# A change to a kernel

A Trainium2 kernel in raw Bass. Each change is traced through the code before it is run; then its result is given, and at the end why.

## The inputs

The reference program's inputs, by name, type and shape:

~~~text
L0_attn_x: float32 [2, 1024, 128]
L0_attn_q_w: float32 [128, 128]
L0_attn_q_b: float32 [128]
L0_attn_k_w: float32 [128, 128]
L0_attn_k_b: float32 [128]
L0_attn_v_w: float32 [128, 128]
L0_attn_v_b: float32 [128]
L0_attn_out_w: float32 [128, 128]
L0_attn_out_b: float32 [128]
L0_attn_proj: float32 [32, 8]
L0_attn_gamma: float32 [128]
L0_attn_beta: float32 [128]
L0_ffn_norm_w: float32 [128]
L0_ffn_wq: float32 [128, 2048]
L0_ffn_keys: float32 [8, 32, 2, 128]
L0_ffn_expert_down: float32 [1024, 128]
L0_ffn_expert_up: float32 [1024, 128]
L1_attn_Wq: float32 [128, 128]
L1_attn_Wk: float32 [128, 128]
L1_attn_Wv: float32 [128, 128]
L1_attn_Wo: float32 [128, 128]
L1_ffn_gate_w: float32 [15, 128]
L1_ffn_fc1_w: float32 [15, 256, 128]
L1_ffn_fc1_b: float32 [15, 256]
L1_ffn_geglu_mult: float32 [15, 128]
L1_ffn_fc2_w: float32 [15, 128, 128]
L1_ffn_fc2_b: float32 [15, 128]
L1_ffn_s_fc1_w: float32 [512, 128]
L1_ffn_s_fc1_b: float32 [512]
L1_ffn_s_geglu_mult: float32 [256]
L1_ffn_s_fc2_w: float32 [128, 256]
L1_ffn_s_fc2_b: float32 [128]
L2_attn_Wq: float32 [2, 128, 128]
L2_attn_Wk: float32 [128, 128]
L2_attn_Wv: float32 [128, 128]
L2_attn_Wo: float32 [128, 256]
L2_ffn_router_weight: float32 [32, 128]
L2_ffn_e_score_bias: float32 [32]
L2_ffn_gate_up_proj: float32 [32, 128, 128]
L2_ffn_down_proj: float32 [32, 128, 64]
L2_ffn_shared_gate_w: float32 [128, 128]
L2_ffn_shared_up_w: float32 [128, 128]
L2_ffn_shared_down_w: float32 [128, 128]
L3_attn_Wq: float32 [128, 1024]
L3_attn_Wk: float32 [128, 1024]
L3_attn_Wv: float32 [128, 1024]
L3_attn_Wg: float32 [128, 1024]
L3_attn_Wa: float32 [128, 16]
L3_attn_ba: float32 [16]
L3_attn_Wo: float32 [1024, 128]
L3_attn_gn_w: float32 [1024]
L3_attn_gn_b: float32 [1024]
L3_ffn_w_gate: float32 [352, 128]
L3_ffn_w_up: float32 [352, 128]
L3_ffn_w_down: float32 [128, 352]
~~~

## The kernel

This version passes the check below. Parts that the changes do not touch are left out, as marked.

~~~python
from contextlib import ExitStack
from itertools import zip_longest
import numpy as np
import concourse.bass as bass
from concourse import mybir
FP32 = mybir.dt.float32
FP32R = mybir.dt.float32r
BF16 = mybir.dt.bfloat16
I32 = mybir.dt.int32
ALU = mybir.AluOpType
ACT = mybir.ActivationFunctionType
AX = mybir.AxisListType
P = 128
B = 2
T = 1024
NT = B * T // P
CT = T // P
# ... lines 18 to 44 left out
    dg_cols dg_rows dg_rows_act dg_rows_dve dg_v dg_v_act dg_v_dve dg_rest
    dh_w_high dh_w_low dh_proj dh_half dh_qk dh_query_decay dh_scaled dh_k_tok dh_k_tok_out dh_decayed_v dh_scores
    dh_exponents dh_exp dh_weighted dh_state dh_states dh_o dh_o_out
    do_loaded do_wg_high do_wg_low do_moments do_means do_var do_std do_gates_ps do_gates do_gated do_out do_added
""")
# ... lines 50 to 56 stand in the diff
    xnT_copied
    stored
"""
class Signal:
    def __init__(self, sem):
        self.sem = sem
        self.base = 1
    def at(self, n):
        return self.base + n
    def passed(self, n):
        self.base += n
class Core:
    def __init__(self, nc, ctx):
        self.nc, self.ctx = nc, ctx
# ... lines 71 to 74 left out
        for names in self.signals:
            signal = Signal(ctx.enter_context(nc.semaphore("__or__".join(names))))
# ... lines 77 to 84 left out
        self.ident = self.keep("ident", [P, P])
# ... lines 86 to 89 left out
        self.banks = ctx.enter_context(nc.psum_tensor("bank", [P, 8, 512], FP32))
        self.bank = [self.banks[:, i, :] for i in range(8)]
    def keep(self, name, shape, dt=FP32):
        return self.ctx.enter_context(self.nc.sbuf_tensor(name, shape, dt))
    def scratch(self, ctx, name, shape, dt=FP32):
        self.names += 1
        return ctx.enter_context(self.nc.sbuf_tensor(f"{name}_{self.names}", shape, dt))
    def counter(self, name):
        return self.counters[name]
def constants(k, x_dram, load=None):
    nc = k.nc
    x_in = k.counter("x_in")
    x_in.base = 0
    with nc.Block() as block:
        @block.sync
        def _(sp):
            sp.dma_start(k.x[:], x_dram.rearrange("b (c p) d -> p (b c) d", p=P)).then_inc(x_in.sem, 16)
            if load is not None:
                load(sp)
            sp.wait_ge(x_in.sem, x_in.at(16))
        @block.scalar
        def _(act):
            for i, c in enumerate(k.counters[names[0]] for names in k.signals):
                if i % 2 and c is not x_in:
                    act.sem_inc(c.sem, 1)
        @block.vector
        def _(dve):
            for i, c in enumerate(k.counters[names[0]] for names in k.signals):
                if i % 2 == 0 and c is not x_in:
                    dve.sem_inc(c.sem, 1)
        @block.gpsimd
        def _(pool):
            nc.gpsimd.memset(k.ones[:], 1.0)
            nc.gpsimd.drain()
            nc.gpsimd.affine_select(k.ident[:], k.ones[:], pattern=[[1, P]], base=0, channel_multiplier=-1,
                                    compare_op=ALU.is_equal, fill=0.0)
            nc.gpsimd.affine_select(k.causal[:], k.ones[:], pattern=[[1, P]], base=0, channel_multiplier=-1,
                                    compare_op=ALU.is_ge, fill=0.0)
# ... lines 128 to 136 left out
class Norm:
    ACT_TILE = GT - 1
    def __init__(self, k, ctx, rms_eps=None):
# ... lines 140 to 169 left out
    def vector(self, dve):
        k, nc, mv, rstd = self.k, self.k.nc, self.k.mv, self.rstd
        self.moments(dve)
        for t in range(NT):
            if t % GT == self.ACT_TILE:
                continue
            nc.vector.tensor_scalar(k.xn[:, t, :], k.x[:, t, :], mv[:, t, 0:1], rstd[:, t:t + 1],
                                    ALU.subtract, ALU.mult).then_inc(self.xn_ready.sem, 1)
# ... lines 178 to 194 left out
    def scales(self, act):
        k, nc = self.k, self.k.nc
        self.roots_of(act)
        for t in range(self.ACT_TILE, NT, GT):
            nc.scalar.activation(k.xn[:, t, :], k.x[:, t, :], ACT.Identity, bias=self.shift[:, t:t + 1],
                                 scale=self.rstd[:, t:t + 1]).then_inc(self.xn_ready_act.sem, 1)
    def copy_turned(self, act, g):
        k = self.k
        act.wait_ge(self.transposed.sem, self.transposed.at(g + 1))
        k.nc.scalar.copy(k.xnT[:, g * 512:(g + 1) * 512], k.bank[g][:]).then_inc(self.copied.sem, 1)
    def passed(self, turn=True, act=NG, dve=NT - NG):
        self.var_ready.passed(self.roots)
        self.std_ready.passed(self.roots)
        self.affine.passed(1)
        self.xn_ready.passed(dve)
        self.xn_ready_act.passed(act)
        self.transposed.passed(NG * turn)
        self.copied.passed(NG * turn)
# ... lines 213 to 216 left out
        block = ctx.enter_context(nc.Block())
        @block.sync
        def _(sp):
            if load is not None:
                load(sp)
        @block.vector
        def _(dve):
            n.vector(dve)
        @block.tensor
        def _(pe):
            if turn:
                n.tensor(pe)
        @block.scalar
        def _(act):
            n.scales(act)
            for g in range(NG if turn else 0):
                n.copy_turned(act, g)
    n.passed(turn)
PK_H, PK_K, PK_TOP = 8, 32, 16
# ... lines 236 to 245 left out
PK_UNDER = 1.0 - 2.0 ** -21
PK_PAIRS = PK_H // 2
class ProductKeys:
    def __init__(self, k, ctx, x_dram, wqT, keysT, downT, up, norm_w):
        nc = k.nc
        self.simw = k.scratch(ctx, "pk_simw", [P, 2 * PK_H * PK_K])
        self.down = k.scratch(ctx, "pk_down", [P, PK_E])
        self.up = k.scratch(ctx, "pk_up", [P, PK_E // P, P])
        self.pick = k.scratch(ctx, "pk_pick", [P, PK_K, PK_K], FP32R)
        loaded, folded, scaled = k.counter("loaded"), k.counter("pk_folded"), k.counter("pk_scaled")
        self.normed = n_ = Norm(k, ctx, RMS_EPS)
        with ExitStack() as inner:
# ... lines 258 to 260 left out
            def load(sp):
# ... lines 262 to 264 left out
                sp.dma_start(self.down[:], downT).then_inc(loaded.sem, 16)
                sp.dma_start(self.up[:], up.rearrange("(c p) d -> p c d", p=P)).then_inc(loaded.sem, 16)
# ... lines 267 to 269 left out
            def _(act):
                n_.scales(act)
            @block.gpsimd
            def _(pool):
                pool.wait_ge(n_.affine.sem, n_.affine.at(1))
                for at in range(0, P, PK_K):
                    rows = slice(at, at + PK_K)
                    own = k.ident[rows, rows].unsqueeze(1 + (at // PK_K + 1) % 2).to_broadcast([PK_K, PK_K, PK_K])
                    nc.gpsimd.tensor_tensor(self.pick[rows, :, :], own, own, ALU.mult)
            @block.tensor
            def _(pe):
                pe.wait_ge(loaded.sem, loaded.at(80))
                for h in range(2 * PK_H):
                    ins = nc.tensor.matmul(k.bank[0][:, h * PK_K:(h + 1) * PK_K], wq[:, h, :], keys[:, h, :],
                                           start=True, stop=True)
                ins.then_inc(folded.sem, 1)
            @block.vector
            def _(dve):
                n_.vector(dve)
                dve.wait_ge(loaded.sem, loaded.at(80))
                nc.vector.tensor_scalar(self.down[:], self.down[:], nw[:, 0:1], None, ALU.mult)
                dve.wait_ge(folded.sem, folded.at(1))
                nc.vector.tensor_scalar(self.simw[:], k.bank[0][:], nw[:, 0:1], None,
                                        ALU.mult).then_inc(scaled.sem, 1)
# ... lines 294 to 296 left out
def product_key_ffn(k, pk, load=None):
# ... lines 298 to 309 left out
    with ExitStack() as ctx:
# ... lines 311 to 315 left out
        both = k.scratch(ctx, "pk_sim_both", [P, 2, PK_H, P], FP32R)
# ... lines 317 to 328 left out
        block = ctx.enter_context(nc.Block())
        @block.sync
        def _(sp):
            if load is not None:
                load(sp)
# ... lines 334 to 337 left out
        def _(pool):
            def split_low(i):
                pool.wait_ge(sim_high.sem, sim_high.at(i + 1))
                nc.gpsimd.tensor_tensor(parts2[:, i % 2, :, 1, :], sims2[:, i % 2].rearrange("p h a k -> p h (a k)"),
                                        parts2[:, i % 2, :, 0, :].bitcast(FP32), ALU.subtract).then_inc(sim_low.sem, 1)
# ... lines 343 to 351 left out
            def add_candidates(i):
                sims, best, cand = sims2[:, i % 2], best2[:, i % 2], cand2[:, i % 2]
                pool.wait_ge(best_ready.sem, best_ready.at(i + 1))
                nc.gpsimd.tensor_tensor(not_best2[:, i % 2], sims[:, :, 1, :], best[:, :, 1, 0:1].to_broadcast([P, PK_H, PK_K]),
                                        ALU.subtract).then_inc(below.sem, 1)
# ... lines 357 to 404 left out
        def _(pe):
# ... lines 406 to 415 left out
            def turn(i, e):
                to = (low_ps, high_ps)[e]
                if e == 0:
                    pe.wait_ge(sim_low.sem, sim_low.at(i + 1))
                    if i >= 3:
                        pe.wait_ge(product_out.sem, product_out.at(i - 2))
                elif 1 <= i < NT - 1:
                    pe.wait_ge(sim_high.sem, sim_high.at(i + 2))
                elif i == NT - 1:
                    pe.wait_ge(gelu.sem, gelu.at(2 * (i - 1)))
                for j in range(HEADS):
                    ins = nc.tensor.transpose(to[:, j * P:(j + 1) * P],
                                              parts2[:, i % 2, HEADS * e + j, :, :].rearrange("p s k -> p (s k)").bitcast(FP32),
                                              k.ident[:])
                ins.then_inc(sim_t.sem, 1)
# ... lines 431 to 528 left out
        def _(act):
            def read_sims(i):
                act.wait_ge(sim.sem, sim.at(i + 1))
                nc.scalar.copy(sims2[:, i % 2].rearrange("p h a k -> p (h a k)"), high_ps).then_inc(sim_out.sem, 1)
                nc.scalar.copy(parts2[:, i % 2, :, 0, :],
                               high_ps.rearrange("p (h n) -> p h n", h=PK_H)).then_inc(sim_high.sem, 1)
            def read_turned(i, e):
                act.wait_ge(sim_t.sem, sim_t.at(2 * i + e + 1))
                nc.scalar.copy(both[:, i % 2, heads_of(e), :].rearrange("p h n -> p (h n)"),
                               (low_ps, high_ps)[e]).then_inc(sim_t_out.sem, 1)
# ... lines 539 to 554 left out
            def read_least(i, e):
                act.wait_ge(rest_found.sem, rest_found.at(2 * i + e + 1))
                nc.scalar.activation(least2[:, i % 2, heads_of(e)], top[:, heads_of(e), PK_TOP - 1], ACT.Relu,
                                     scale=PK_UNDER).then_inc(least_ready.sem, 1)
# ... lines 559 to 739 left out
class ExpertInputs:
    def __init__(self, k, ctx, m, raw, units_dram, gate_dram, key_bias_dram=None, down_bias_dram=None):
# ... lines 742 to 747 left out
        self.loaded = k.counter("loaded_" + m.tag)
# ... lines 749 to 751 left out
    def load(self, sp):
# ... lines 753 to 777 left out
def experts_ffn(k, ew, load_next=None):
    nc, m, new = k.nc, ew.m, not ew.ready
    ew.ready = True
# ... lines 781 to 783 left out
    E, C, U = m.experts, m.columns, m.units
# ... lines 785 to 791 left out
     rounded, hidden, down, down_out, turned, added, stored) = [k.counter(n) for n in names]
# ... lines 793 to 805 left out
    with ExitStack() as ctx:
# ... lines 807 to 818 left out
        block = ctx.enter_context(nc.Block())
# ... lines 820 to 825 left out
        over = lambda a, n: a.unsqueeze(2).to_broadcast([P, n, E])
        product_of = lambda i: hid[:, i, :] if i < AHEAD else prod_ps[i % 2]
        @block.sync
        def _(sp):
            def store_comb(g):
                sp.wait_ge(comb_out.sem, comb_out.at(g + 1))
                sp.dma_start(k.comb_dram[0:C, group_of(g)], comb_rows[0:C, g % 2, :]).then_inc(stored.sem, 16)
            def spread_comb(i):
                g, u = divmod(i, U)
                if u == 0:
                    sp.wait_ge(stored.sem, stored.at(16 * (g + 1)))
                if i >= COMB_SLOTS:
                    sp.wait_ge(weighted.sem, weighted.at(i - COMB_SLOTS + 1))
                for h in range(m.halves):
                    rows = slice(h * P // m.halves, (h + 1) * P // m.halves)
                    c = u * m.halves + h
                    sp.dma_start(comb[rows, i % COMB_SLOTS, :], k.comb_dram[c:c + 1, group_of(g)]
                                 .to_broadcast([P // m.halves, 512])).then_inc(comb_in[i % COMB_SLOTS].sem, 16)
            store_comb(0)
            for i in range(ALL):
                if i in STORE:
                    store_comb(STORE[i])
                spread_comb(i)
                if i == U // 2 and load_next is not None:
                    load_next(sp)
        @block.gpsimd
        def _(pool):
            def leave_low(u):
                pool.wait_ge(w_high.sem, w_high.at(u + 1))
                nc.gpsimd.tensor_tensor(low[:, u, :], raw[:, u, 0:3 * P], high[:, u, :].bitcast(FP32),
                                        ALU.subtract).then_inc(w_low_pool.sem, 1)
            def split_hidden(i):
                pool.wait_ge(rounded.sem, rounded.at(i + 1))
                nc.gpsimd.tensor_tensor(hid_low[:, i % HB, :], hid[:, i % HB, :], hid_high[:, i % HB, :].bitcast(FP32),
                                        ALU.subtract).then_inc(hidden.sem, 1)
            nc.gpsimd.memset(tok[:], 0.0).then_inc(cleared.sem, 1)
            EARLY = POOL_UNITS // 2
            if new:
                for u in range(EARLY):
                    leave_low(u)
            for i in range(ALL):
                if new and EARLY + i < POOL_UNITS:
                    leave_low(EARLY + i)
                split_hidden(i)
# ... lines 870 to 969 left out
        def _(act):
            def normalise(t):
                nc.scalar.activation(k.xn[:, t, :], k.x[:, t, :], ACT.Identity, bias=shift[:, t:t + 1],
                                     scale=rstd[:, t:t + 1]).then_inc(xn_ready_act.sem, 1)
# ... lines 974 to 1208 left out
def favor_attention(k, a):
# ... lines 1210 to 1219 left out
    with ExitStack() as ctx:
# ... lines 1221 to 1237 left out
        rows = ((vb, "fv_vb"), (ob, "fv_ob"), (gamma, "fv_gamma"), (beta, "fv_beta"))
        n_loads = 16 * (len(loads) + len(rows))
        block = ctx.enter_context(nc.Block())
        bank = k.bank
# ... lines 1242 to 1248 left out
        turned = lambda n: n - n // CT
# ... lines 1250 to 1253 left out
        def _(sp):
            for to, name in loads:
                sp.dma_start(to[:], a[name]).then_inc(loaded.sem, 16)
            for to, name in rows:
                sp.dma_start(to[:], a[name].to_broadcast([P, P])).then_inc(loaded.sem, 16)
        @block.gpsimd
        def _(pool):
# ... lines 1261 to 1285 left out
            nc.gpsimd.memset(val[:, :, :, D:D + 1], 1.0).then_inc(set_up.sem, 1)
# ... lines 1287 to 1300 left out
        def _(pe):
# ... lines 1302 to 1323 left out
            def turn_keys(n):
                pe.wait_ge(features.sem, features.at(2 * (n // GT) + 2))
                if n >= 1:
                    pe.wait_ge(k_tok_out.sem, k_tok_out.at(turned(n)))
# ... lines 1328 to 1342 left out
            def add_past(n):
                pe.wait_ge(state_new.sem, state_new.at(turned(n)))
# ... lines 1345 to 1381 left out
            def turn_attention(n):
                pe.wait_ge(attn.sem, attn.at(n + 1))
                nc.tensor.transpose(tok_ps[:, 0:P], at_tok[:].rearrange("p h d -> p (h d)"), k.ident[:]).then_inc(attn_t.sem, 1)
# ... lines 1385 to 1399 left out
            pe.wait_ge(set_up.sem, set_up.at(1))
# ... lines 1401 to 1420 left out
        def _(act):
# ... lines 1422 to 1427 left out
            def read_keys(n):
                act.wait_ge(k_tok.sem, k_tok.at(turned(n) + 1))
                nc.scalar.copy(ktok[:, n % 2, :], key_ps[:]).then_inc(k_tok_out.sem, 1)
            def read_sums(n):
                act.wait_ge(sums.sem, sums.at(n + 1))
                nc.scalar.copy(sums_sb[:], sum_ps[:]).then_inc(sums_out.sem, 1)
            def read_attention(n):
                act.wait_ge(attn_t.sem, attn_t.at(n + 1))
                nc.scalar.copy(at_T[:], tok_ps[:, 0:P]).then_inc(attn_t_out.sem, 1)
# ... lines 1437 to 1442 left out
            act.wait_ge(set_up.sem, set_up.at(1))
# ... lines 1444 to 1459 left out
        def _(dve):
# ... lines 1461 to 1478 left out
            def renew_state(n):
                dve.wait_ge(state_ps.sem, state_ps.at(turned(n) + 1))
# ... lines 1481 to 1505 left out
            def invert(i):
                dve.wait_ge(std_ready.sem, std_ready.at(i + 1))
                nc.vector.reciprocal(rstd[:, BEGINS[i]:ENDS[i]], std[:, BEGINS[i]:ENDS[i]]).then_inc(rstd_ready.sem, 1)
# ... lines 1509 to 1520 left out
            dve.wait_ge(set_up.sem, set_up.at(1))
# ... lines 1522 to 1575 left out
def position_attention(k, a):
    nc = k.nc
    names = ("loaded", "po_tile", "po_qkv", "po_qkv_out", "po_attn", "po_attn_t", "po_attn_t_out", "po_out", "po_added")
    loaded, tile_in, qkv, qkv_out, attn, attn_t, attn_t_out, out, added = [k.counter(n) for n in names]
    H, D = PO_H, PO_D
    with ExitStack() as ctx:
# ... lines 1582 to 1589 left out
        def load(sp):
# ... lines 1591 to 1593 left out
        norm(k, load=load)
        block = ctx.enter_context(nc.Block())
        bank = k.bank
# ... lines 1597 to 1599 left out
        def _(pool):
            with pool.Fori(0, CT // 2) as j:
                pool.wait_ge(qkv.sem, qkv.at(2 * j))
                for odd in range(2):
                    for b in range(B):
                        ins = nc.gpsimd.tensor_copy(xt[:, odd, b, :], k.xnT[:, bass.ts(b * CT + 2 * j + odd, P)])
                    ins.then_inc(tile_in.sem, 1)
# ... lines 1607 to 1635 left out
        def _(act):
            def read(c, odd):
                act.wait_ge(qkv.sem, qkv.at(c + 1))
                if not isinstance(c, int) or c >= 2:
                    act.wait_ge(attn.sem, attn.at(c - 1))
                for b in range(B):
                    nc.scalar.activation(qk[:, odd, b, :], qkv_ps[odd][b][:, 0:2 * P], ACT.Relu)
                    ins = nc.scalar.copy(v[:, odd, b, :], qkv_ps[odd][b][:, 2 * P:3 * P])
                ins.then_inc(qkv_out.sem, 1)
            def read_turned(c):
                act.wait_ge(attn_t.sem, attn_t.at(c + 1))
                nc.scalar.copy(at_T[:].rearrange("p b d -> p (b d)"), turn_ps[:, 0:B * P]).then_inc(attn_t_out.sem, 1)
            read(0, 0)
            with act.Fori(0, CT // 2 - 1) as j:
                for odd in range(2):
                    read(2 * j + odd + 1, 1 - odd)
                    read_turned(2 * j + odd)
            read(CT - 1, 1)
            read_turned(CT - 2)
            read_turned(CT - 1)
# ... lines 1656 to 1697 left out
            attend(CT - 1, 1)
            add(CT - 2)
            add(CT - 1)
    loaded.passed(48)
    for sig in (tile_in, qkv, qkv_out, attn, attn_t, attn_t_out, out, added):
# ... lines 1703 to 1709 stand in the diff
             "ro_out", "ro_added")
    (loaded, set_up, x_in, proj, turned, v_ps, v_out, scores, maxed, exped, probs_t, low_out, high_out, summed, normed,
     out_t, out_t_out, out, added) = [k.counter(n) for n in names]
    H, R = RO_H, RO_H + 1
    SCALE = float(P) ** -0.5
    with ExitStack() as ctx:
        s = lambda name, shape, dt=FP32: k.scratch(ctx, "ro_" + name, shape, dt)
# ... lines 1717 to 1719 left out
        zeros = s("zeros", [P, P])
        xb = s("xb", [P, T])
        rot, part = s("rot", [P, R, T]), s("part", [P, 2, 512])
        v = s("v", [P, CT, P])
        probs, probsT = s("probs", [P, 2, T]), s("probs_t", [P, 2, CT, P])
# ... lines 1725 to 1730 stand in the diff
        norm(k, load=load)
        block = ctx.enter_context(nc.Block())
        bank = k.bank
        U = CT * H
        halves = lambda qt: [(i, min((qt + 1) * P - i * 512, 512)) for i in range(2) if (qt + 1) * P > i * 512]
# ... lines 1736 to 1741 stand in the diff
            nc.gpsimd.affine_select(mask16[:], zeros[:], pattern=[[-1, P]], base=0, channel_multiplier=1,
                                    compare_op=ALU.is_ge, fill=-BIG).then_inc(set_up.sem, 1)
# ... lines 1744 to 1749 stand in the diff
            pe.wait_ge(set_up.sem, set_up.at(1))
            with pe.Fori(0, B) as b:
                pe.wait_ge(added.sem, added.at(CT * b))
                n = 0
                for half in range(2):
                    for r in range(R):
                        if n >= 3:
                            pe.wait_ge(turned.sem, turned.at(2 * R * b + n - 2))
# ... lines 1758 to 1767 left out
                def score(u):
                    qt, h = divmod(u, H)
                    if u < 2:
                        pe.wait_ge(turned.sem, turned.at(2 * R * (b + 1)))
# ... lines 1772 to 1783 left out
                def turn(u):
                    qt, h = divmod(u, H)
                    pe.wait_ge(exped.sem, exped.at(U * b + u + 1))
                    pe.wait_ge(low_out.sem, low_out.at(U * b + u))
                    for i, width in halves(qt):
                        if i:
                            pe.wait_ge(high_out.sem, high_out.at(HIGH * b + u - HIGH))
                        for c in range(width // P):
                            ins = nc.tensor.transpose(bank[4 + i][:, c * P:(c + 1) * P],
                                                      probs[:, u % 2, i * 512 + c * P:i * 512 + (c + 1) * P], k.ident[:])
                    ins.then_inc(probs_t.sem, 1)
# ... lines 1795 to 1806 left out
                def turn_out(qt):
                    pe.wait_ge(normed.sem, normed.at(U * b + H * (qt + 1)))
                    pe.wait_ge(added.sem, added.at(CT * b + qt))
                    for hh in range(H):
                        ins = nc.tensor.transpose(bank[7][:, hh * P:(hh + 1) * P], o_tok[:, hh, :], k.ident[:])
# ... lines 1812 to 1818 left out
                for u in range(U + 4):
                    if u < U:
                        score(u)
                    if u >= 3 and (u - 3) % H == H - 1:
                        turn_out((u - 3) // H)
                    if 2 <= u <= U + 1:
                        weigh(u - 2)
                    if u >= 3 and (u - 3) % H == H - 1:
# ... lines 1827 to 1832 stand in the diff
                act.wait_ge(v_ps.sem, v_ps.at(b + 1))
                act.wait_ge(summed.sem, summed.at(U * b))
                for i in range(2):
                    ins = nc.scalar.copy(v[:, 4 * i:4 * i + 4, :].rearrange("p c d -> p (c d)"), bank[6 + i][:])
                ins.then_inc(v_out.sem, 1)
                def exponentiate(u):
# ... lines 1839 to 1842 left out
                    for i, width in halves(qt):
                        ins = nc.scalar.activation(probs[:, u % 2, i * 512:i * 512 + width], bank[2 * (u % 2) + i][:, 0:width],
                                                   ACT.Exp, bias=nmx[:, u % 2:u % 2 + 1], scale=SCALE,
                                                   accum_out=sums[:, u % 4, i:i + 1])
                    ins.then_inc(exped.sem, 1)
                def read_high(u):
# ... lines 1849 to 1852 left out
                    nc.scalar.copy(probsT[:, u % 2, 4:4 + width // P, :].rearrange("p c d -> p (c d)"),
                                   bank[5][:, 0:width]).then_inc(high_out.sem, 1)
                for u in range(U + 4):
                    if u >= 3 and (u - 3) % H == H - 1:
                        act.wait_ge(out_t.sem, out_t.at(CT * b + (u - 3) // H + 1))
                        nc.scalar.copy(o_T[:], bank[7][:, 0:H * P]).then_inc(out_t_out.sem, 1)
                    if u < U:
# ... lines 1860 to 1867 stand in the diff
                for half in range(2):
                    cols = slice(half * 512, (half + 1) * 512)
                    for r in range(R):
                        dve.wait_ge(proj.sem, proj.at(2 * R * b + n + 1))
                        if n == 0:
                            dve.wait_ge(scores.sem, scores.at(U * b))
                        nc.vector.tensor_tensor(part[:, 0, :], bank[2 * (n % 3)][:], cos[:, cols], ALU.mult)
                        nc.vector.tensor_tensor(part[:, 1, :], bank[2 * (n % 3) + 1][:], sin[:, cols], ALU.mult)
                        nc.vector.drain()
                        nc.vector.tensor_tensor(rot[:, r, cols], part[:, 0, :], part[:, 1, :],
                                                ALU.add).then_inc(turned.sem, 1)
# ... lines 1879 to 1894 left out
                def read_low(u):
# ... lines 1896 to 1905 left out
                    nc.vector.reciprocal(rec[:, u % 4:u % 4 + 1], sums[:, u % 4, 0:1])
# ... lines 1907 to 1916 left out
                for u in range(U + 4):
                    if u < U:
                        row_max(u)
                    if 2 <= u <= U + 1:
                        normalise(u - 2)
                    if 1 <= u <= U:
                        read_low(u - 1)
# ... lines 1924 to 1929 stand in the diff
        sig.passed(B)
    for sig in (proj, turned):
        sig.passed(B * 2 * R)
    for sig in (scores, maxed, exped, probs_t, low_out, summed, normed):
        sig.passed(B * U)
# ... lines 1935 to 1937 left out
F4_I = 352
F4_BLOCK = 16
F4_MAX = 6.0
F4_SCALE_MIN = 1e-12
F4_EXPONENT = 0x7F800000
F4_ROUND = 1.5 * 2.0 ** 22
F4_TIES_DOWN = 1.0 - 2.0 ** -22
F4_CHUNKS = [(0, P), (P, P), (2 * P, F4_I - 2 * P)]
class Fp4Scratch:
    def __init__(self, k, ctx, n):
        s = lambda name, m, dt=FP32: k.scratch(ctx, "f4_" + name, [P, m], dt)
        self.scale, self.inv = s("scale", n // F4_BLOCK), s("inv", n // F4_BLOCK)
        self.near, self.step, self.n = s("near", n), s("step", n, I32), n
def blocked(t):
    return t.rearrange("p (b e) -> p b e", e=F4_BLOCK)
def over(scale):
    return scale.unsqueeze(2).to_broadcast([P, scale.shape[1], F4_BLOCK])
def fp4_round_up(nc, f, x):
    scale, inv, near, step = f.scale[:], f.inv[:], f.near[:], f.step[:]
    nc.vector.tensor_reduce(scale, blocked(x), axis=AX.X, op=ALU.max, apply_absolute_value=True)
# ... lines 1958 to 1970 left out
    return nc.vector.tensor_tensor(near, near, step.bitcast(FP32), ALU.add)
def fp4(nc, f, x, out):
    fp4_round_up(nc, f, x)
    nc.vector.drain()
    nc.vector.tensor_tensor(f.near[:], f.near[:], f.step[:].bitcast(FP32), ALU.subtract)
    nc.vector.drain()
    return nc.vector.tensor_tensor(blocked(out), blocked(f.near[:]), over(f.scale[:]), ALU.mult)
class Fp4Weights:
    def __init__(self, k, ctx, a):
        nc = k.nc
        self.up = k.scratch(ctx, "f4_up", [P, 2, F4_I])
        self.down = k.scratch(ctx, "f4_down", [P, 3, P])
        self.rows = k.scratch(ctx, "f4_rows", [P, 2, 3, P])
        self.cols = k.scratch(ctx, "f4_cols", [P, F4_I])
        self.k, self.dram, self.loaded = k, a, k.counter("f4_loaded")
    def load(self, sp):
        for i, name in enumerate(("f4_gate", "f4_upw")):
# ... lines 1988 to 2028 stand in the diff
             "f4_h_rounded", "f4_last", "f4_h_t", "f4_h_t_out", "f4_out", "f4_added")
    (x_up, x_rounded, x_t, x_copied, products, gated, hidden, h_up, h_rounded, last_rounded, h_t, h_t_out, out, added) = [
        k.counter(n) for n in names]
    S = 2
    NS = NT // S
    W = S * F4_I
    GW = GT * P
    ON_DVE = GT - 1
    with ExitStack() as ctx:
        s = lambda name, shape: k.scratch(ctx, "f4_" + name, shape)
        n_ = Norm(k, ctx)
        f_x = [Fp4Scratch(k, ctx, GW) for _ in range(2)]
        f_h = [Fp4Scratch(k, ctx, W) for _ in range(2)]
        sg, h, hq = s("sg", [P, S, F4_I]), s("h", [P, S, F4_I]), s("hq", [P, 2, S, F4_I])
        hT = s("ht", [P, S, 3, P])
        unused = s("unused", [P, 1])
        block = ctx.enter_context(nc.Block())
        bank = k.bank
# ... lines 2047 to 2049 left out
        def _(pool):
            def round_x(g):
                f = f_x[g % 2]
                pool.wait_ge(x_up.sem, x_up.at(g + 1))
                nc.gpsimd.tensor_tensor(f.near[:], f.near[:], f.step[:].bitcast(FP32), ALU.subtract)
                nc.gpsimd.drain()
                nc.gpsimd.tensor_tensor(blocked(x_of(g)), blocked(f.near[:]), over(f.scale[:]),
                                        ALU.mult).then_inc(x_rounded.sem, 1)
            def round_hidden(i):
                f = f_h[i % 2]
                pool.wait_ge(h_up.sem, h_up.at(i + 1))
                nc.gpsimd.tensor_tensor(f.near[:], f.near[:], f.step[:].bitcast(FP32), ALU.subtract)
                nc.gpsimd.drain()
                if i >= 2:
                    pool.wait_ge(h_t.sem, h_t.at(i - 1))
                nc.gpsimd.tensor_tensor(blocked(hq_of(i)), blocked(f.near[:]), over(f.scale[:]),
                                        ALU.mult).then_inc(h_rounded.sem, 1)
            for g in range(3):
                round_x(g)
            for i in range(NS - 1):
                round_hidden(i)
                if i == 1:
                    round_x(3)
# ... lines 2073 to 2124 left out
        def _(act):
            def copy_x(g):
                act.wait_ge(x_t.sem, x_t.at(g + 1))
                nc.scalar.copy(k.xnT[:, g * GW:(g + 1) * GW], bank[7][:]).then_inc(x_copied.sem, 1)
            def gate(i):
                for j in range(S):
# ... lines 2131 to 2133 left out
                    nc.scalar.activation(sg[:, j, :], bank[j][:, 0:F4_I], ACT.Silu).then_inc(gated.sem, 1)
            def read_turned(i):
                act.wait_ge(h_t.sem, h_t.at(i + 1))
                if i >= 1:
                    act.wait_ge(out.sem, out.at(i))
                n = F4_CHUNKS[2][1]
                for j in range(S):
                    nc.scalar.copy(hT[:, j, 0:2, :].rearrange("p c d -> p (c d)"), bank[4 + j][:, 0:2 * P])
                    nc.scalar.copy(hT[0:n, j, 2, :], bank[4 + j][0:n, 2 * P:3 * P]).then_inc(h_t_out.sem, 1)
            n_.roots_of(act)
            for t in range(ON_DVE, NT):
                nc.scalar.activation(k.xn[:, t, :], k.x[:, t, :], ACT.Identity, bias=n_.shift[:, t:t + 1],
                                     scale=n_.rstd[:, t:t + 1]).then_inc(n_.xn_ready_act.sem, 1)
# ... lines 2147 to 2204 left out
    n_.passed(turn=False, act=NT - ON_DVE, dve=0)
# ... lines 2206 to 2228 left out
def decay_heads(k, a, x_parts, values, stats):
    nc = k.nc
    D, NP, H = DE_D, DE_PAIRS, DE_H
# ... lines 2232 to 2248 left out
    with ExitStack() as ctx:
# ... lines 2250 to 2257 left out
        cols = s("cols", [P, NT, P])
        rows = s("rows", [P, NT * P], FP32R)
# ... lines 2260 to 2273 left out
        scale, shift = s("scale", [P, NP, B]), s("shift", [P, NP, B])
# ... lines 2275 to 2281 left out
        block = ctx.enter_context(nc.Block())
        bank = k.bank
# ... lines 2284 to 2286 left out
        flat = lambda t: t[:].rearrange("p t h -> p (t h)")
# ... lines 2288 to 2290 left out
        def _(sp):
            sp.dma_start(wa[:], a["de_wa"]).then_inc(loaded.sem, 16)
            sp.dma_start(ba[:], a["de_ba"].to_broadcast([P, H])).then_inc(loaded.sem, 16)
            sp.dma_start(wv[:], a["de_wv"]).then_inc(loaded.sem, 16)
            sp.dma_start(w[:], a["de_w"]).then_inc(qk_loaded.sem, 16)
            sp.wait_ge(rows_ps.sem, rows_ps.at(NG))
            sp.dma_start(wg, a["de_wg"]).then_inc(out_loaded.sem, 16)
            sp.dma_start(wo, a["de_wo"].rearrange("(c p) d -> p c d", p=P)).then_inc(out_loaded.sem, 16)
            sp.dma_start(gn_w, a["de_gn_w"]).then_inc(out_loaded.sem, 16)
            sp.dma_start(gn_b, a["de_gn_b"]).then_inc(out_loaded.sem, 16)
            sp.dma_start(mean_w, a["de_mean"]).then_inc(out_loaded.sem, 16)
        @block.gpsimd
        def _(pool):
# ... lines 2304 to 2306 left out
            nc.gpsimd.affine_select(mask16[:].rearrange("p (g n) -> p g n", g=GT),
                                    cols[:, 0:GT, :], pattern=[[0, GT], [1, P]], base=0,
                                    channel_multiplier=-1, compare_op=ALU.is_ge, fill=-BIG).then_inc(tables.sem, 1)
            pool.wait_ge(wv_high_ready.sem, wv_high_ready.at(1))
            nc.gpsimd.tensor_tensor(wv_low[:], wv[:], wv_high[:].bitcast(FP32), ALU.subtract).then_inc(wv_low_ready.sem, 1)
# ... lines 2312 to 2314 left out
            def split_weights(p):
                pool.wait_ge(w_high_ready.sem, w_high_ready.at(p + 1))
                nc.gpsimd.tensor_tensor(w_low[:, p % 2, :], w[:, p, :], w_high[:, p % 2, :].bitcast(FP32),
                                        ALU.subtract).then_inc(w_low_ready.sem, 1)
# ... lines 2319 to 2336 left out
            nc.gpsimd.tensor_tensor(wv_low[:], wg, wv_high[:].bitcast(FP32), ALU.subtract).then_inc(wg_low_ready.sem, 1)
        @block.tensor
        def _(pe):
# ... lines 2340 to 2375 left out
            def project_query(n):
# ... lines 2377 to 2379 left out
                if n >= 1:
                    pe.wait_ge(scaled.sem, scaled.at(n))
# ... lines 2382 to 2394 left out
            def spread_query_decay(n):
                p, q, g = place(n)
                pe.wait_ge(qk_ready.sem, qk_ready.at(2 * n + 1))
                nc.tensor.matmul(query_ps[:], pick_queries[:, 2 * p:2 * p + 2, :].rearrange("p h d -> p (h d)"),
                                 rows[:, g * 512:(g + 1) * 512], start=True, stop=True).then_inc(query_decay.sem, 1)
# ... lines 2400 to 2429 left out
            def attend(n):
# ... lines 2431 to 2433 left out
                pe.wait_ge(scaled.sem, scaled.at(n + 1))
# ... lines 2435 to 2481 left out
            for n in range(NU):
# ... lines 2483 to 2491 left out
                if n + 1 == NU:
                    pe.wait_ge(wg_low_ready.sem, wg_low_ready.at(1))
                    pe.wait_ge(scaled.sem, scaled.at(NU))
# ... lines 2495 to 2512 left out
        def _(act):
# ... lines 2514 to 2518 left out
            def round_weights(p):
                if p >= 2:
                    act.wait_ge(proj.sem, proj.at(2 * NG * (p - 1)))
                nc.scalar.copy(w_high[:, p % 2, :], w[:, p, :]).then_inc(w_high_ready.sem, 1)
            def tanh_half(n):
                for i, ps in enumerate((query_ps, key_ps)):
                    act.wait_ge(proj.sem, proj.at(2 * n + i + 1))
                    nc.scalar.activation(th[:, i, :], ps[:], ACT.Tanh, scale=0.5).then_inc(half.sem, 1)
            def read_keys(n):
# ... lines 2528 to 2530 left out
                nc.scalar.copy(ktok[:], key_ps[:]).then_inc(k_tok_out.sem, 1)
# ... lines 2532 to 2542 left out
            def read_attention(n):
                p, q, g = place(n)
                act.wait_ge(o_ps_ready.sem, o_ps_ready.at(n + 1))
                nc.scalar.copy(values[:, p, g * 512:(g + 1) * 512], o_ps[:]).then_inc(o_out.sem, 1)
            def open_gates(m):
# ... lines 2548 to 2550 left out
                nc.scalar.activation(sg[:, m % AHEAD, :], gates_banks[m % AHEAD][:], ACT.Tanh, scale=0.5).then_inc(gates.sem, 1)
            n_.scales(act)
            act.wait_ge(loaded.sem, loaded.at(48))
            nc.scalar.copy(wv_high[:], wv[:]).then_inc(wv_high_ready.sem, 1)
            for g in range(NG):
                act.wait_ge(n_.transposed.sem, n_.transposed.at(g + 1))
                nc.scalar.copy(x_parts[0][:, g * 512:(g + 1) * 512], bank[g][:]).then_inc(x_high.sem, 1)
# ... lines 2558 to 2566 left out
            nc.scalar.activation(flat(expcum), flat(ncum), ACT.Exp, scale=-1.0).then_inc(decays.sem, 1)
            act.wait_ge(diff.sem, diff.at(2))
            nc.scalar.activation(flat(rest), flat(rest), ACT.Exp).then_inc(rest_ready.sem, 1)
# ... lines 2570 to 2578 left out
            for m in range(10, 2 * NT, 2):
                read_values(m)
                if m in (24, 26):
                    i = (m - 24) // 2
                    act.wait_ge(rows_ps.sem, rows_ps.at(i + 1))
                    nc.scalar.copy(rows[:, i * 512:(i + 1) * 512], bank[i][:]).then_inc(rows_act.sem, 1)
            tanh_half(0)
            read_keys(0)
            for n in range(NU):
# ... lines 2588 to 2596 left out
                if n == NU - NG:
                    act.wait_ge(out_loaded.sem, out_loaded.at(80))
                    nc.scalar.copy(wv_high[:], wg).then_inc(wg_high_ready.sem, 1)
# ... lines 2600 to 2607 left out
            nc.scalar.activation(std[:], var[:], ACT.Sqrt, scale=4.0).then_inc(std_ready.sem, 1)
# ... lines 2609 to 2611 left out
        def _(dve):
# ... lines 2613 to 2623 left out
            def scale_queries(n):
                dve.wait_ge(query_decay.sem, query_decay.at(n + 1))
                nc.vector.tensor_tensor(qs[:, n % 3, :], qf[:, n % 2, :], query_ps[:], ALU.mult).then_inc(scaled.sem, 1)
# ... lines 2627 to 2697 left out
            for g in range(NG):
# ... lines 2699 to 2701 left out
                nc.vector.tensor_tensor(x_parts[1][:, part], bank[g][:], x_parts[0][:, part].bitcast(FP32),
                                        ALU.subtract).then_inc(x_low.sem, 1)
# ... lines 2704 to 2715 left out
            nc.vector.scalar_tensor_tensor(la[:], z[:], -1.0, ln[:], op0=ALU.mult, op1=ALU.subtract).then_inc(alpha_ready.sem, 1)
# ... lines 2717 to 2719 left out
            nc.vector.tensor_scalar_mul(flat(ncum), gate_bank[:, 0:NT * H], -1.0).then_inc(diff.sem, 1)
# ... lines 2721 to 2723 left out
            nc.vector.tensor_tensor(flat(rest), gate_bank[:, NT * H:2 * NT * H], flat(ncum), ALU.add).then_inc(diff.sem, 1)
            nc.vector.tensor_tensor(cols[:, :, CUM_LOW].bitcast(FP32R), by_tile(gate_bank[:, 0:NT * H]),
                                    cols[:, :, CUM_HIGH], ALU.subtract).then_inc(diff.sem, 1)
# ... lines 2727 to 2731 left out
            nc.vector.tensor_tensor(cols[:, :, DEC_LOW].bitcast(FP32R), expcum[:], cols[:, :, DEC_HIGH],
                                    ALU.subtract).then_inc(cols_ready.sem, 1)
            dve.wait_ge(decays.sem, decays.at(2))
            nc.vector.memset(state_bank[:], 0.0).then_inc(tables.sem, 1)
            for m in range(13, 2 * NT, 2):
                read_values(m)
                if m in (25, 27):
                    i = 2 + (m - 25) // 2
                    dve.wait_ge(rows_ps.sem, rows_ps.at(i + 1))
                    nc.vector.tensor_copy(rows[:, i * 512:(i + 1) * 512], bank[i][:]).then_inc(rows_dve.sem, 1)
# ... lines 2742 to 2788 left out
def program(nc, a, out):
    with ExitStack() as ctx:
        k = Core(nc, ctx)
        f4 = Fp4Weights(k, ctx, a)
        with ExitStack() as outer:
            raw = k.scratch(outer, "raw", [P, max(GEGLU.units, SWIGLU.units), max(GEGLU.width, SWIGLU.width)])
            geglu = ExpertInputs(k, outer, GEGLU, raw, a["geglu_units"], a["geglu_gate"], None, a["geglu_down_bias"])
            swiglu = ExpertInputs(k, outer, SWIGLU, raw, a["swiglu_units"], a["swiglu_gate"], a["swiglu_key_bias"])
            with ExitStack() as inner:
                pk = ProductKeys(k, inner, a["x_in"], a["pk_wqT"], a["pk_keysT"], a["pk_downT"], a["pk_up"], a["pk_norm_w"])
                product_key_ffn(k, pk, geglu.load)
                favor_attention(k, a)
                product_key_ffn(k, pk)
            with ExitStack() as inner:
                ew = ExpertWeights(k, inner, geglu)
                experts_ffn(k, ew)
                position_attention(k, a)
# ... lines 2806 to 2815 stand in the diff
        store(k, out)
def store(k, out):
    nc = k.nc
    stored = k.counter("stored")
    with nc.Block() as block:
        @block.sync
        def _(sp):
            sp.dma_start(out.rearrange("b (c p) d -> p (b c) d", p=P), k.x[:]).then_inc(stored.sem, 16)
            sp.wait_ge(stored.sem, stored.at(16))
def lay_out(inputs):
# ... lines 2826 to 2837 left out
    mult = np.concatenate([f["L1_ffn_geglu_mult"], f["L1_ffn_s_geglu_mult"].reshape(2, P)])
# ... lines 2839 to 2846 left out
    up = np.concatenate([gu[:, :, 1].reshape(16, P, P), f["L2_ffn_shared_up_w"][None]])
# ... lines 2848 to 2895 left out
~~~

## The check

Each version is built for the chip and then run in the instruction-level simulator with its race detector on. The run must end, and the outputs must be finite and agree with the reference within bounds. A version can fail by a data race, a semaphore race, a deadlock, NaN or inf, wrong values, a read of memory that it has not written, or a refusal by the build. The simulator fills memory that was never written with NaN and refuses most reads of bytes that still belong to an earlier tile.

## Change 1, to the kernel above

~~~diff
--- before.py
+++ after.py
@@ -50,7 +50,7 @@
 COUNTERS = """
     units_in_0 units_in_1 units_in_2 units_in_3 loaded_geglu loaded_swiglu comb_stored
     comb_in_0 comb_in_1 comb_in_2 comb_in_3 comb_in_4
-    loaded set_up f4_loaded f4_rounded f4_turned dh_loaded
+    loaded set_up f4_loaded f4_cleared f4_scaled f4_rounded f4_turned dh_loaded
     x_in
     norm_var_ready norm_std_ready norm_affine
     xn_ready_act xn_ready xn_transposed
@@ -1703,7 +1703,7 @@
         sig.passed(CT)
 RO_H = 2
 ROPE_BASE = 10000.0
-def rope_attention(k, a):
+def rope_attention(k, a, f4):
     nc = k.nc
     names = ("loaded", "set_up", "ro_x_in", "ro_proj", "ro_turned", "ro_v", "ro_v_out", "ro_scores", "ro_max", "ro_exp",
              "ro_probs_t", "ro_probs_t_low", "ro_probs_t_high", "ro_sum", "ro_norm", "ro_out_t", "ro_out_t_copied",
@@ -1725,6 +1725,7 @@
         mx, nmx = s("mx", [P, 2, 2]), s("nmx", [P, 2])
         sums, rec = s("sums", [P, 4, 2]), s("rec", [P, 4])
         o_tok, o_T = s("o", [P, H, P]), s("o_t", [P, H * P])
+        f4.scratch(ctx)
         def load(sp):
             for to, name in ((w, "ro_w"), (wv, "ro_wv"), (wo, "ro_wo"), (cos, "ro_cos"), (sin, "ro_sin")):
                 sp.dma_start(to[:], a[name]).then_inc(loaded.sem, 16)
@@ -1736,6 +1737,8 @@
         HIGH = U // 2
         @block.gpsimd
         def _(pool):
+            f4.clear(pool)
+            nc.gpsimd.drain()
             nc.gpsimd.memset(zeros[:], 0.0)
             nc.gpsimd.tensor_copy(ident16[:], k.ident[:])
             nc.gpsimd.drain()
@@ -1744,6 +1747,7 @@
             with pool.Fori(0, B) as b:
                 pool.wait_ge(v_ps.sem, v_ps.at(b))
                 nc.gpsimd.tensor_copy(xb[:], k.xnT[:, bass.ts(b, T)]).then_inc(x_in.sem, 1)
+            f4.round(pool)
         @block.tensor
         def _(pe):
             pe.wait_ge(loaded.sem, loaded.at(80))
@@ -1827,6 +1831,7 @@
                         project_out((u - 3) // H)
                     if 1 <= u <= U:
                         turn(u - 1)
+            f4.turn(pe)
         @block.scalar
         def _(act):
             with act.Fori(0, B) as b:
@@ -1860,8 +1865,10 @@
                         exponentiate(u)
                     if H * 4 <= u - 1 < U:
                         read_high(u - 1)
+            f4.read_turned(act)
         @block.vector
         def _(dve):
+            f4.find_scales(dve)
             dve.wait_ge(loaded.sem, loaded.at(80))
             with dve.Fori(0, B) as b:
                 n = 0
@@ -1924,6 +1931,7 @@
                         nc.vector.drain()
                     if u >= 3 and (u - 3) % H == H - 1:
                         add((u - 3) // H)
+    f4.passed()
     loaded.passed(80)
     set_up.passed(1)
     for sig in (x_in, v_ps, v_out):
@@ -1988,41 +1996,67 @@
             for c, (at, n) in enumerate(F4_CHUNKS):
                 sp.dma_start(self.rows[0:n, i, c, :], self.dram[name][at:at + n, :]).then_inc(self.loaded.sem, 16)
         sp.dma_start(self.cols[:], self.dram["f4_downw"]).then_inc(self.loaded.sem, 16)
-    def quantise(self):
-        k, rows, cols, loaded = self.k, self.rows, self.cols, self.loaded
-        nc = k.nc
-        rounded, turned = k.counter("f4_rounded"), k.counter("f4_turned")
-        with ExitStack() as inner:
-            f_rows, f_cols = Fp4Scratch(k, inner, 6 * P), Fp4Scratch(k, inner, F4_I)
-            block = inner.enter_context(nc.Block())
-            @block.gpsimd
-            def _(pool):
-                nc.gpsimd.memset(rows[F4_CHUNKS[2][1]:P, :, 2, :], 0.0).then_inc(loaded.sem, 16)
-            @block.vector
-            def _(dve):
-                dve.wait_ge(loaded.sem, loaded.at(16 * 8))
-                flat = rows[:].rearrange("p i c d -> p (i c d)")
-                fp4(nc, f_rows, flat, flat).then_inc(rounded.sem, 1)
-                fp4(nc, f_cols, cols[:], cols[:]).then_inc(rounded.sem, 1)
-            @block.tensor
-            def _(pe):
-                pe.wait_ge(rounded.sem, rounded.at(2))
-                for i in range(2):
-                    for c, (at, n) in enumerate(F4_CHUNKS):
-                        nc.tensor.transpose(k.bank[i][:, at:at + n], rows[0:n, i, c, :], k.ident[0:n, 0:n])
-                for c, (at, n) in enumerate(F4_CHUNKS):
-                    ins = nc.tensor.transpose(k.bank[2][0:n, c * P:(c + 1) * P], cols[:, at:at + n], k.ident[:])
-                ins.then_inc(turned.sem, 1)
-            @block.scalar
-            def _(act):
-                act.wait_ge(turned.sem, turned.at(1))
-                for i in range(2):
-                    nc.scalar.copy(self.up[:, i, :], k.bank[i][:, 0:F4_I])
-                for c, (at, n) in enumerate(F4_CHUNKS):
-                    nc.scalar.copy(self.down[0:n, c, :], k.bank[2][0:n, c * P:(c + 1) * P])
-        loaded.passed(16 * 8)
-        rounded.passed(2)
-        turned.passed(1)
+    def scratch(self, ctx):
+        self.f_rows, self.f_cols = Fp4Scratch(self.k, ctx, 6 * P), Fp4Scratch(self.k, ctx, F4_I)
+        self.parts = ((self.f_rows, self.rows[:].rearrange("p i c d -> p (i c d)")), (self.f_cols, self.cols[:]))
+    def clear(self, pool):
+        self.k.nc.gpsimd.memset(self.rows[F4_CHUNKS[2][1]:P, :, 2, :], 0.0).then_inc(self.k.counter("f4_cleared").sem, 1)
+    def find_scales(self, dve):
+        nc, loaded, cleared, scaled = self.k.nc, self.loaded, self.k.counter("f4_cleared"), self.k.counter("f4_scaled")
+        dve.wait_ge(loaded.sem, loaded.at(16 * 7))
+        dve.wait_ge(cleared.sem, cleared.at(1))
+        for f, w in self.parts:
+            nc.vector.tensor_reduce(f.scale[:], blocked(w), axis=AX.X, op=ALU.max, apply_absolute_value=True)
+        nc.vector.drain()
+        for f, w in self.parts:
+            nc.vector.tensor_scalar(f.scale[:], f.scale[:], 1.0 / F4_MAX, F4_SCALE_MIN, ALU.mult, ALU.max)
+        nc.vector.drain()
+        for f, w in self.parts:
+            nc.vector.reciprocal(f.inv[:], f.scale[:])
+        nc.vector.drain()
+        for f, w in self.parts:
+            nc.vector.tensor_scalar_mul(f.inv[:], f.inv[:], F4_TIES_DOWN).then_inc(scaled.sem, 1)
+    def round(self, pool):
+        nc, scaled, rounded = self.k.nc, self.k.counter("f4_scaled"), self.k.counter("f4_rounded")
+        pool.wait_ge(scaled.sem, scaled.at(2))
+        for f, w in self.parts:
+            near, step = f.near[:], f.step[:].bitcast(FP32)
+            nc.gpsimd.tensor_tensor(blocked(near), blocked(w), over(f.inv[:]), ALU.mult)
+            nc.gpsimd.drain()
+            nc.gpsimd.tensor_tensor(w, near, near, ALU.mult)
+            nc.gpsimd.drain()
+            nc.gpsimd.tensor_scalar(step, w, 4.0, F4_ROUND, ALU.is_ge, ALU.mult)
+            nc.gpsimd.tensor_scalar(w, w, 16.0, 2.0 * F4_ROUND, ALU.is_ge, ALU.mult)
+            nc.gpsimd.drain()
+            nc.gpsimd.tensor_tensor(step, step, w, ALU.add)
+            nc.gpsimd.drain()
+            nc.gpsimd.tensor_scalar(step, step, F4_ROUND, None, ALU.add)
+            nc.gpsimd.drain()
+            nc.gpsimd.tensor_tensor(near, near, step, ALU.add)
+            nc.gpsimd.drain()
+            nc.gpsimd.tensor_tensor(near, near, step, ALU.subtract)
+            nc.gpsimd.drain()
+            nc.gpsimd.tensor_tensor(blocked(w), blocked(near), over(f.scale[:]), ALU.mult).then_inc(rounded.sem, 1)
+    def turn(self, pe):
+        k, nc, rounded, turned = self.k, self.k.nc, self.k.counter("f4_rounded"), self.k.counter("f4_turned")
+        pe.wait_ge(rounded.sem, rounded.at(2))
+        for i in range(2):
+            for c, (at, n) in enumerate(F4_CHUNKS):
+                nc.tensor.transpose(k.bank[i][:, at:at + n], self.rows[0:n, i, c, :], k.ident[0:n, 0:n])
+        for c, (at, n) in enumerate(F4_CHUNKS):
+            ins = nc.tensor.transpose(k.bank[2][0:n, c * P:(c + 1) * P], self.cols[:, at:at + n], k.ident[:])
+        ins.then_inc(turned.sem, 1)
+    def read_turned(self, act):
+        k, nc, turned = self.k, self.k.nc, self.k.counter("f4_turned")
+        act.wait_ge(turned.sem, turned.at(1))
+        for i in range(2):
+            nc.scalar.copy(self.up[:, i, :], k.bank[i][:, 0:F4_I])
+        for c, (at, n) in enumerate(F4_CHUNKS):
+            nc.scalar.copy(self.down[0:n, c, :], k.bank[2][0:n, c * P:(c + 1) * P])
+    def passed(self):
+        self.loaded.passed(16 * 7)
+        for name, n in (("f4_cleared", 1), ("f4_scaled", 2), ("f4_rounded", 2), ("f4_turned", 1)):
+            self.k.counter(name).passed(n)
 def fp4_ffn(k, f4):
     nc = k.nc
     names = ("f4_x_up", "f4_x_rounded", "f4_x_t", "f4_x_copied", "f4_products", "f4_gated", "f4_h", "f4_h_up",
@@ -2806,10 +2840,9 @@
                 experts_ffn(k, ew, swiglu.load)
             with ExitStack() as inner:
                 ew = ExpertWeights(k, inner, swiglu)
+                experts_ffn(k, ew, f4.load)
+                rope_attention(k, a, f4)
                 experts_ffn(k, ew)
-                rope_attention(k, a)
-                experts_ffn(k, ew, f4.load)
-        f4.quantise()
         fp4_ffn(k, f4)
         decay_attention(k, a)
         fp4_ffn(k, f4)
~~~

### Trace

1. Hunks in order.
 - COUNTERS: adds `f4_cleared`, `f4_scaled`.
 - `rope_attention` takes `f4` and calls `f4.scratch(ctx)`: two `Fp4Scratch` tiles for 768 and 352 columns.
 - Pool: `f4.clear` and a drain come first, `f4.round` after the Fori.
 - PE: `f4.turn` after the Fori, writing banks 0, 1, 2.
 - ACT: `f4.read_turned` after the Fori, writing `up` and `down`.
 - DVE: `f4.find_scales` at the front.
 - `f4.passed()` after the block.
 - `quantise` is split into these methods, and the rounding moves to Pool with new arithmetic using `w` as temporary.
 - `program`: `f4.load` moves to the SWIGLU experts call before rope, and `f4.quantise()` goes.

2. Semaphore initial values. Every counter but `x_in` starts at base 1, and `constants` adds 1 from ACT (odd index) or DVE (even index). The two new names are each one signal in the plain list. Two insertions leave the parity of all later names unchanged, and each new signal gets its 1 in an earlier block. How the lists are combined, and the total count, are in lines left out. Two more against the 256 hardware semaphores on the core, of which some are reserved, is small growth.

3. `loaded`. `load` issues 2 x 3 + 1 = 7 DMAs of 16, so 112. `find_scales` waits `loaded.at(16 * 7)` = 113 = 1 + 112. Full totals are needed, so no partial count can meet it; the Trainium skill's DMA page says that only the full 16 per DMA means landed, and 113 needs all seven. The old memset's 16 on this semaphore has become `f4_cleared`, waited at 1 + 1 = 2. `passed` adds 112, 1, 2, 2, 1, matching the increments.

4. Does the load still precede use? `load_next(sp)` is called at `i == U // 2` in the first SWIGLU `experts_ffn`, whose block ends before rope starts. The targets `rows` and `cols` are allocated in `Fp4Weights.__init__`, outside every inner stack, so no scratch overlays them while DMAs are in flight. The memset covers partitions 96..127 of chunk 2; the DMAs write 0..95 there. These are disjoint bytes, and together all 768 columns on 128 partitions are written. `cols` is written whole.

5. Removed waits: the old block had DVE on `loaded` 128, PE on `rounded` 2, ACT on `turned` 1. The new chain is DVE on loaded and cleared, Pool on `scaled.at(2)`, PE on `rounded.at(2)`, ACT on `turned.at(1)`. Pool overwrites `w` only after `scaled` 3, which follows both DVE reductions reading `w`. That orders the cross-engine write after read and, transitively, after the load.

6. DVE. Pass one reduces rows to 48 scales and cols to 22. A drain separates each of scale, reciprocal and tie factor. Each `tensor_scalar_mul` increments `scaled`; `scaled` at 3 needs both. Scale writes were drained before those instructions. The next DVE work, the `loaded.at(80)` wait and the loop, touches other tiles. Every scale is at least 1e-12, so the reciprocal of a zero block is finite and zero times it is 0.

7. Pool `round`, first part. `near = w * inv`, drain, `w = near * near`, drain. Then `tensor_scalar(step, w, ...)` and `tensor_scalar(w, w, ...)` follow with no drain. Does the second overwrite what the first still reads? Each core serves the same partitions in both, and the skill's GPSIMD page says a core starts instruction N+1 once it has finished its share of N; the hazard it warns of is another core's partitions. Neither reads across partitions. After that comes a drain, then step + w, drain, + F4_ROUND, drain, add, drain, subtract, drain, final product. Each read after write has a drain between. The second part uses other tiles.

8. Do the values match? F4_ROUND = 1.5 * 2^22, with spacing 0.5 there. For |near| < 2: step = R. For 2 <= |near| < 4: R + R = 2R, spacing 1. For |near| >= 4: R + R + 2R = 4R, spacing 2. These are the FP4 grids 0.5, 1, 2. At near = 2 - 2^-23 the square is about 4 - 2^-21, representable below 4, so the threshold is not crossed early. Maximum |near| is just under 6. Adding then subtracting `step` with an SBUF write between rounds in fp32. The old formula's middle lines are left out, but the visible constants and the final near - step, times scale, agree. The tie factor is still in `inv`.

9. Operand legality: Pool touches only SBUF. The int32 `step` tile is viewed as FP32 for both writes and reads. `over(f.inv[:])` broadcasts like the passing `over(f.scale[:])` on Pool. `tensor_scalar` with two immediates on Pool appears in no printed passing line; the skill does not list it as barred.

10. PSUM banks 0, 1, 2 in `turn`. Last readers: scores for u = 14 use banks 0 and 1, u = 15 banks 2 and 3, read by `exponentiate` as `bank[2 * (u % 2) + i]`. PE's own `turn(15)` waited `exped.at(U * b + 16)`, and ACT's increment is on the last activation of u = 15, so earlier ACT reads are complete. `row_max` on DVE feeds that exponential's bias; its wait is in lines 1839-1842, not printed. Projections in banks 0..5 were read before `turned` let score(0) start. Is bank 0 also the output of `project_out`? Its lines are left out, but it runs at u = 4, 6, ... among scores alternating over banks 0..3, while visible output work uses bank 7.

11. PE and ACT order. ACT reads only after `turned`, incremented by the last of nine transposes; the TensorE page states that matmuls, which transposes are, complete in program order. `bank[2][0:96, 256:384]` fits the [96, 128] transpose. Later writers of banks 0..2 are in the next block.

12. Deadlock? Pool increments `cleared` before any wait; DVE waits on it and on DMAs already issued. DVE then runs the loop. Pool's loop waits `v_ps.at(b)`, then `round` waits on a `scaled` already sent. PE waits on Pool after its last loop work, ACT on PE. No cycle: `set_up` comes after `clear`, unconditionally.

13. Space: 768 + 768 + 48 + 48 = 1632 words and 352 + 352 + 22 + 22 = 748, together 9520 bytes more per partition during rope, with the expert weights still held. The total cannot be formed from the printed lines. The old scratch was allocated after `outer` closed, so this remains an open risk rather than a finding.

14. Forecast: no fault follows from the printed lines. The riskiest new access is Pool overwriting `w` while DVE may still read it, closed by `pool.wait_ge(scaled.sem, scaled.at(2))`; next is PE reusing banks 0..2, closed by `turn(15)` waiting on `exped`. Remaining doubt lies with space and the builder's acceptance of Pool `tensor_scalar`. A pass is expected.

Verdict before the run: it passes the check (chance of passing: 79 in 100).

### Result

The version passed the check. It also gave the right result on a Trainium2 chip.

## Why change 1 passed

A near version failed with a data race:

~~~text
RaceCondition: Serialization hazard (Pool instruction with Q7 core 6 writing SBUF partitions 96-111 then Pool instruction with Q7 core 0 writing SBUF partitions 96-111): the earlier instruction is Pool instruction #743 and engine Pool is only synchronized with Pool instructions through #742 when the current instruction issues; two Q7 cores both reading, or both writing, the same 16 SBUF partitions at the same time can corrupt data and hang the Pool engine (seen on trn2 hardware). Make the Pool engine wait for the earlier instruction's completion before it issues the current one.
Earlier instruction:
[cut]
~~~

From that version to this one:

~~~diff
--- before.py
+++ after.py
@@ -1738,4 +1738,6 @@
         @block.gpsimd
         def _(pool):
+            f4.clear(pool)
+            nc.gpsimd.drain()
             nc.gpsimd.memset(zeros[:], 0.0)
             nc.gpsimd.tensor_copy(ident16[:], k.ident[:])
@@ -1743,5 +1745,4 @@
             nc.gpsimd.affine_select(mask16[:], zeros[:], pattern=[[-1, P]], base=0, channel_multiplier=1,
                                     compare_op=ALU.is_ge, fill=-BIG).then_inc(set_up.sem, 1)
-            f4.clear(pool)
             with pool.Fori(0, B) as b:
                 pool.wait_ge(v_ps.sem, v_ps.at(b))
~~~

The place most easily broken is on Pool, where `f4.clear` meets the other Pool writes. Its memset covers `rows[F4_CHUNKS[2][1]:P, :, 2, :]`, which is partitions 96 to 127. Q7 cores are counted from an operand's start partition, so core 0 writes 96-111 here. In a full-height Pool instruction core 6 writes those partitions.

In the near version `f4.clear(pool)` came directly after the `affine_select` into `mask16`, with no drain or wait between. The message names core 6 writing partitions 96-111, then core 0, with Pool synchronised only through #742. Instruction #743 is likely that `affine_select`, and the later one the clear. The buffers differ, so the message's rule decides: two cores both writing the same 16 partitions at once can corrupt data and hang Pool.

Here `f4.clear(pool)` stands first, followed by `nc.gpsimd.drain()`, so the full-height `memset(zeros[:], 0.0)` starts after the clear has finished. The version passed in the simulator and gave the right result on the chip. `round` uses full-height operands, with one core map throughout. The old `quantise` had this memset as its block's only Pool instruction.

The trace in hindsight. The forecast was right, but the deciding place was not examined. Step 1 notes that `f4.clear` "and a drain come first"; no step asks why the drain is there. Step 4 tests the memset only for byte overlap with the DMAs, and step 7 tests the core map only inside `round`, whose operands share one start. Steps 2 and 10 rested partly on left-out lines, and step 13 could not form the space total. The pass settles that the 9520 added bytes fit and that the build takes Pool's `tensor_scalar` with two immediates.

To carry over. When a Pool instruction on a partition slice that does not start at 0 is added or moved, map its cores from the slice's start and check for a drain or wait between it and each Pool instruction before or after it where both read, or both write, those partitions with different cores, even in another buffer.
